# A change to a kernel

A Trainium2 kernel in raw Bass. Each change is traced through the code before it is run; then its result is given, and at the end why.

## The inputs

From the reference program:

~~~python
kernel_name = 'mk_metaformer_d1_conv_nchw512_r4_4e329b'
~~~

The reference program's inputs, by name, type and shape:

~~~text
x: float32 [4, 128, 32, 32]
L0_conv_w_scale1: float32 [32, 128, 1, 1]
L0_conv_gn1_g: float32 [32]
L0_conv_gn1_b: float32 [32]
L0_conv_w_cata: float32 [9, 32, 3, 3]
L0_conv_w_catb: float32 [9, 32, 3, 3]
L0_conv_w_catc: float32 [9, 32, 3, 3]
L0_conv_w_catd: float32 [9, 32, 3, 3]
L0_conv_w_scale2: float32 [32, 160, 1, 1]
L0_conv_gn2_g: float32 [32]
L0_conv_gn2_b: float32 [32]
L0_conv_w_scale3: float32 [128, 32, 1, 1]
L0_conv_gn3_g: float32 [128]
L0_conv_gn3_b: float32 [128]
L0_ffn_gate_w: float32 [8, 128]
L0_ffn_w1: float32 [8, 512, 128]
L0_ffn_b1: float32 [8, 512]
L0_ffn_w2: float32 [8, 128, 512]
L0_ffn_b2: float32 [8, 128]
~~~

## The kernel

This version passes the check below. Parts that the changes do not touch are left out, as marked.

~~~python
from contextlib import ExitStack
import concourse.bass as bass
import numpy as np
from concourse import mybir
from concourse.alu_op_type import AluOpType as ALU
ACT = mybir.ActivationFunctionType
F32 = mybir.dt.float32
F16 = mybir.dt.float16
I32 = mybir.dt.int32
U32 = mybir.dt.uint32
AX_X = mybir.AxisListType.X
P = 128
B, C, HH, WW = 4, 128, 32, 32
HW = HH * WW
T = B * HW
CI = 32
KK = 9
DILS = (1, 4, 8, 12)
ND = len(DILS)
PAD = max(DILS)
WP = HH + 2 * PAD
HALF = HW // 2
RH = HH // 2
PT = HW // P
TT = T // P
E, HID = 8, 512
HC = HID // P
NQ = 2 * TT
STEP = 2 * P
NJ = (2 * T + E * (STEP - 1)) // STEP
LN_C_EPS, GN_EPS, LN_T_EPS = 1e-6, 1e-5, 1e-5
SX = 2.0 ** 7
SW = 2.0 ** 8
SF = 2.0 ** 12
COLS = {}
def _cols():
    at = 0
    for name, n in (("gn", 6), ("w1", CI), ("gate", E), ("wcat", KK * ND * KK), ("w2", 5 * CI),
                    ("w3", C), ("ident", P), ("avg", P), ("group", P), ("fold", 4 * KK), ("iota8", E),
                    ("count", NJ), ("row", 1)):
        COLS[name] = (at, at + n)
        at += n
    return at
NS = _cols()
WX = {"w1": (0, HID), "w2": (HID, 2 * HID), "b1": (2 * HID, 2 * HID + HC), "b2": (2 * HID + HC, 2 * HID + HC + 1)}
NWX = WX["b2"][1]
# ... lines 47 to 49 left out
def shape_constants():
    c32 = np.zeros((P, NS - COLS["ident"][0]), np.float32)
    base = COLS["ident"][0]
    def put(name, value, rows=P):
        a, b = COLS[name]
        c32[:rows, a - base:b - base] = value
# ... lines 56 to 63 left out
    put("iota8", np.arange(E))
    put("count", np.arange(1, NJ + 1))
    put("row", np.arange(P)[:, None])
    c16 = np.zeros((P, NC16), np.float16)
# ... lines 68 to 77 left out
def build(nc, x, small, c16, experts, out):
    ctx = ExitStack()
    with ctx:
        def sb(name, shape, dt=F32):
            return ctx.enter_context(nc.sbuf_tensor(name, shape, dt))
        def sem(name):
            return ctx.enter_context(nc.semaphore(name))
        X = sb("X", [P, T])
        prm = sb("prm", [P, NS])
        k16 = sb("k16", [P, NC16], F16)
        WALL = sb("WALL", [P, E, NWX])
        SCR = sb("SCR", [P, 2 * TT * C + STEP])
        RG = sb("RG", [P, P + E])
        WC1 = sb("WC1", [P, CI])
        WCS = sb("WCS", [P, 2, KK * ND * KK], F16)
        WCB = sb("WCB", [P, KK, ND, P // 2], F16)
        W2B = sb("W2B", [P, 5, P])
        W3Z = sb("W3Z", [P, B, P])
        MV = sb("MV", [P, 4, HW])
        MSQ, VAR, LOG = MV[:, 0, :], MV[:, 1, :], MV[:, 2:4, :]
        Z = sb("Z", [P, HW])
        RX = sb("RX", [P, 2 * WP * WP])
        XD = RX[:, 0:WP * WP].rearrange("p (h w) -> p h w", w=WP)
        XP = [RX[:, (2 + i) * WP * WP // 2:(3 + i) * WP * WP // 2].bitcast(F16).rearrange("p (h w) -> p h w", w=WP)
              for i in range(2)]
        HI = [slice(0, P // 2), slice(P // 2, P)]
        LO = HI[::-1]
        XTL = RX[:, 0:TT * (C + E)].rearrange("p (t n) -> p t n", t=TT)
        st = sb("st", [P, 2, 6])
        aff = sb("aff", [P, 16])
        FE = sb("FE", [P, 2, PT * B * KK])
        mx = sb("mx", [P, ND, PT * B])
        FHL = sb("FHL", [P, ND, PT * B * KK, 2], F16)
        FT = sb("FT", [P, ND, HW], F16)
        PRF = sb("PRF", [P, 8 * HW + STEP])
        PR = PRF[:, 0:8 * HW].rearrange("p (a n) -> p a n", a=8)
        DIRECT = MV[:, 0:2, :]
        SUM1, SUM2, RING, OWN = PR[:, 0:2, :], PR[:, 2:4, :], PR[:, 4:7, :], PR[:, 7, :]
        R3 = PR[:, 0:4, :]
        NROW = C
        XN = SCR[:, TT * C:TT * C + TT * NROW].rearrange("p (t n) -> p t n", n=NROW)
        XSQ = PR[:, 0:T // HW, :].rearrange("p a n -> p (a n)")
        Y2 = Z
        Y3_BANK = (0, 2, 6, 0)
        TOKEN_BANK = (5, 2, 3)
        OHN = 16
        OHR = SCR[:, 0:TT * C].bitcast(F16).rearrange("p (m r n) -> p m r n", r=P, n=OHN)
        OHQ = PR[:, :, :].rearrange("p a n -> p (a n)")[:, 0:3 * TT * NQ].bitcast(F16).rearrange(
            "p (m v q n) -> p m v q n", v=3, q=NQ, n=OHN)
        WIDE = RX[:, TT * (C + E):2 * WP * WP].bitcast(F16)
        IOTA_R = WIDE[:, 0:P * OHN].rearrange("p (r n) -> p r n", n=OHN)
        YIN = SCR[:, 0:2 * TT * C].rearrange("p (j t c) -> p j t c", j=2, c=C)
        CMB = PR[:, 0:2, :].rearrange("p s (i n) -> p s i n", n=C)
        OUT = PR[:, 2:4, :]
# ... lines 132 to 143 left out
        q16, r16 = sb("q16", [P, 2 * TT], F16), sb("r16", [P, 2 * TT], F16)
        ge = FHL[:, :, :, :].rearrange("p d g v -> p (d g v)").bitcast(F32)[:, 0:2 * NJ * E].rearrange(
            "p (v n) -> p v n", v=2)
        at = sb("at", [P, 4, NJ])
        ati = sb("ati", [P, 2, NJ], I32)
        dst = sb("dst", [P, NQ])
        dsti = sb("dsti", [P, 3, NQ], I32)
        gates = sb("gates", [P, 2, TT])
        NR = 8
        NWE = 4
        GX = RX[:, 0:NR * C].rearrange("p (r n) -> p r n", r=NR)
        YS = RX[:, NR * C:2 * NR * C].rearrange("p (r n) -> p r n", r=NR)
        WE = RX[:, 2 * NR * C:2 * NR * C + NWE * NWX].rearrange("p (s n) -> p s n", s=NWE)
        XTA, YTA = SCR, PRF
        GF = MV[:, 2:4, :]
        GY = MV[:, 0, :].rearrange("p (s n) -> p s n", n=C)
        PS = ctx.enter_context(nc.psum_tensor("PS", [P, 8, 512], F32))
        xr = nc.dram_tensor("token_rows", [T, NROW], F32).ap()
        yr = nc.dram_tensor("expert_rows", [2 * T, C], F32).ap()
        def prm_(name):
            a, b = COLS[name]
            return prm[:, a:b]
        def k16_(name):
            a, b = C16[name]
            return k16[:, a:b]
        def bank(i, n=512):
            return PS[:, i, 0:n]
        def banks2(i):
            return PS[:, i:i + 2, :].rearrange("p a n -> p (a n)")
        def tap_view(t, d, k, r0=0, rows=HH):
            oy, ox = PAD + d * (k // 3 - 1) + r0, PAD + d * (k % 3 - 1)
            return t[:, oy:oy + rows, ox:ox + WW]
        def plane(v):
            return v.rearrange("p (h w) -> p h w", w=WW)
        small_in, c16_in = sem("small_in"), sem("c16_in")
        w_in = [sem(f"w_in{w}") for w in range(2)]
        x_in = [sem(f"x_in{b}") for b in range(B)]
        wmean_done = sem("wmean_done")
# ... lines 182 to 203 left out
        tstat_done, tvar_done, tstd_done, taff_done = sem("tstat_done"), sem("tvar_done"), sem("tstd_done"), sem("taff_done")
        xn_done, rows_out = sem("xn_done"), [sem(f"rows_out{b}") for b in range(B)]
        gsub_done, gexp_done = sem("gsub_done"), sem("gexp_done")
        mask_done, rank_done = sem("mask_done"), sem("rank_done")
        scatter_ready = sem("scatter_ready")
        zeros_done, si_done = sem("zeros_done"), sem("si_done")
        qr_done, ohr_done, ohq_done = sem("qr_done"), sem("ohr_done"), sem("ohq_done")
        dest_done, steps_done, pad_done = sem("dest_done"), sem("steps_done"), sem("pad_done")
        we_ready = sem("we_ready")
        gather_ready = sem("gather_ready")
        g_in = [sem(f"g_in{j}") for j in range(8)]
        y_out = [sem(f"y_out{j}") for j in range(8)]
        xt_done, xtc_done, h_done, gelu_done = sem("xt_done"), sem("xtc_done"), sem("h_done"), sem("gelu_done")
        y_done, yt_done, to_done, ys_done = sem("y_done"), sem("yt_done"), sem("to_done"), sem("ys_done")
        y_in = [sem(f"y_in{i}") for i in range(2 * B)]
        comb_done, ot_done, fin_done = sem("comb_done"), sem("ot_done"), sem("fin_done")
# ... lines 220 to 223 left out
        PLAN = ('SsDssEsss', 'SsDssEsss', 'SsDssEsss', 'SPsPsDsPE')
        NPR = ND * KK
        def of_kind(kinds, n):
            return sum(1 for m in range(n) if PLAN[m // KK][m % KK] in kinds)
        FB_BANK = (2, 3, 4)
        def product_buffer(n):
            d, kind = n // KK, PLAN[n // KK][n % KK]
            return {"S": SUM2[:, d % 2, :], "D": SUM1[:, d % 2, :], "E": OWN, "s": RING[:, of_kind("s", n) % 3, :],
                    "P": DIRECT[:, of_kind("P", n) % 2, :]}[kind]
        TOP = 3
        SOFTMAX_STEPS = (0, 1, 2, 3, 4, 6)
        FILTERS_AT = 2 * TOP + 8
        LOGITS_AT = (8, 9, 9, 10, 11, 12, 12, 13, 14)
        FIRST_FILTERS_AFTER = 5
        ACCUMULATE = []
# ... lines 239 to 248 left out
        def accumulated(d, what):
            return 2 + [a[1:] for a in ACCUMULATE].index((d, what, 1))
        NPAIR = NQ // 2
        OLAG, WLEAD = 1, 2
        SPILL = E - 1
        TURN_OUT_LAG = SPILL + 2
        AHEAD = 30
        def turned_by(j):
            if j < 0:
                return 2
            lead = 2 + min(3, j // 3) if j < 12 else max(2, 5 - (j - 8) // 4)
            return max(turned_by(j - 1), min(NPAIR, j + 1 + lead))
        def part(j, name):
            a, b = WX[name]
            return WE[:, j % NWE, a:b]
        def first_layer(j, c):
            at = (c % 2) * STEP
            return PS[:, 2 + 2 * (j % 2) + c // 2, at:at + STEP]
        IN, OUT_T = PS[:, 0, 0:STEP], PS[:, 1, 0:STEP]
        def second_layer(j):
            return PS[:, 6 + j % 2, 0:STEP]
        def column(engine, j):
            return nc.values_load(ati[0:1, 1, j:j + 1], engines=(engine,), min_val=0, max_val=2 * T - 1,
                                  skip_runtime_bounds_check_because="a step begins at a slot of its expert")
        def load_outputs(engine, b, h):
            t0 = b * PT + h * PT // 2
            engine.dma_start(YIN[:, :, t0:t0 + PT // 2, :].rearrange("p c t n -> p c (t n)"),
                             yr.rearrange("(p c t) n -> p c (t n)", c=2, t=TT)[:, :, t0 * C:(t0 + PT // 2) * C]
                             ).then_inc(y_in[2 * b + h], 16)
        block = ctx.enter_context(nc.Block())
        @block.sync
        def _(sp):
            sp.dma_start(prm[:, :], small).then_inc(small_in, 16)
            for b in (1, 3):
                sp.dma_start(X[:, b * HW:(b + 1) * HW], x[b]).then_inc(x_in[b], 16)
            sp.dma_start(WALL[:, 0:E // 2, :], experts[:, 0:E // 2, :]).then_inc(w_in[0], 16)
            for b in range(B):
                sp.wait_ge(xn_done, PT * (b + 1))
                sp.dma_start(xr[b * HW:(b + 1) * HW, :].rearrange("(i p) n -> p i n", p=P),
                             XN[:, b * PT:(b + 1) * PT, :]).then_inc(rows_out[b], 16)
            for j in range(NR):
                sp.wait_ge(y_out[j], 16 * ((NQ - 1 - j) // NR + 1))
# ... lines 291 to 300 left out
        def _(pool):
# ... lines 302 to 313 left out
            def chain(ins):
                steps[0] += 1
                ins.then_inc(pool_step, 1)
                pool.wait_ge(pool_step, steps[0])
# ... lines 318 to 345 left out
            for b in range(B):
                pool.wait_ge(rows_out[b], 16)
            def gather(q):
                if q >= NR and q % 2 == 0:
                    pool.wait_ge(xt_done, (q - NR) // 2 + 1)
                    pool.sem_inc(pool_held, 1)
                nc.gpsimd.indirect_dma_start(GX[:, q % NR, :], None, xr, bass.IndirectOffsetOnAxis(
                    ap=dsti[:, 1, q:q + 1].bitcast(U32), axis=0)).then_inc(g_in[q % NR], 16)
            def scatter(q):
                if q % 2 == 0:
                    pool.wait_ge(ys_done, q // 2 + 1)
                    pool.sem_inc(pool_held, 1)
                nc.gpsimd.indirect_dma_start(yr, bass.IndirectOffsetOnAxis(ap=dsti[:, 2, q:q + 1].bitcast(U32), axis=0),
                                             YS[:, q % NR, :], None).then_inc(y_out[q % NR], 16)
            pool.wait_ge(gather_ready, 1)
            pool.sem_inc(pool_held, 1)
            for q in range(NQ + AHEAD):
                if q < NQ:
                    gather(q)
                if q == AHEAD:
                    pool.wait_ge(scatter_ready, 1)
                    pool.sem_inc(pool_held, 1)
                if q >= AHEAD:
                    scatter(q - AHEAD)
        @block.scalar
        def _(act):
            steps = [0]
            def inverse_std(out_, var, done):
                steps[0] += 1
                nc.scalar.activation(out_, var, ACT.Ln).then_inc(ln_done, 1)
                act.wait_ge(ln_done, steps[0])
                nc.scalar.activation(out_, out_, ACT.Exp, scale=-0.5).then_inc(done, 1)
# ... lines 378 to 380 left out
            act.dma_start(k16[:, :], c16).then_inc(c16_in, 16)
            act.dma_start(WALL[:, E // 2:E, :], experts[:, E // 2:E, :]).then_inc(w_in[1], 16)
            for b in range(B):
                act.wait_ge(x_in[b], 16)
# ... lines 385 to 400 left out
            nc.scalar.activation(XP[1][(r,) + inner], plane(Z[r, :]), ACT.Relu,
                                 bias=aff[r, 7:8], scale=aff[r, 6:7]).then_inc(xh_done, 1)
            def evacuate_logits(d):
                act.wait_ge(logit_done, d + 1)
                if d >= 2:
                    act.wait_ge(tlog_done, d - 1)
                for h in range(2):
                    nc.scalar.activation(LOG[:, d % 2, h * HALF:(h + 1) * HALF], PS[:, h, :],
                                         ACT.Copy, scale=1.0 / (SX * SW)).then_inc(log_done, 1)
            def exponential(d):
                act.wait_ge(fsub_done, d + 1)
                nc.scalar.activation(FE[:, d % 2, :], FE[:, d % 2, :], ACT.Exp).then_inc(fexp_done, 1)
                act.wait_ge(fn_done, d + 1)
                nc.scalar.activation(FHL[:, d, :, 0], FE[:, d % 2, :], ACT.Copy).then_inc(fhi_done, 1)
            def evacuate_filters(d):
                act.wait_ge(ft_done, d + 1)
                nc.scalar.activation(FT[0:8 * KK, d, :], PS[0:8 * KK, 5, :].bitcast(F16), ACT.Copy).then_inc(ftc_done, 1)
            for d in range(ND):
                evacuate_logits(d)
                exponential(d)
                evacuate_filters(d)
            act.wait_ge(gn2v_done, 1)
            inverse_std(aff[:, 3:4], aff[:, 1:2], gn2s_done)
            act.wait_ge(gn2a_done, 1)
            nc.scalar.activation(Y2[:, :], banks2(6), ACT.Relu, bias=aff[:, 5:6], scale=aff[:, 4:5]).then_inc(y2_done, 1)
            def relu3(images):
                part = slice(images[0], images[-1] + 1)
                act.wait_ge(gn3v_done, images[-1] + 1)
                inverse_std(mv3[:, 5, part], mv3[:, 4, part], gn3s_done)
                act.wait_ge(gn3a_done, images[-1] + 1)
                for b in images:
                    nc.scalar.activation(R3[:, b, :], banks2(Y3_BANK[b]), ACT.Relu,
                                         bias=mv3[:, 8, b:b + 1], scale=mv3[:, 7, b:b + 1]).then_inc(r3_done, 1)
            def evacuate_tokens(b, groups=range(PT // 2)):
                for g in (b * PT // 2 + i for i in groups):
                    act.wait_ge(tok_done, g + 1)
                    nc.scalar.activation(XTL[:, 2 * g:2 * g + 2, :].rearrange("p a n -> p (a n)"),
                                         PS[:, TOKEN_BANK[g % 3], 0:2 * (C + E)], ACT.Copy).then_inc(tokc_done, 1)
            def token_scale(b):
                act.wait_ge(tvar_done, b + 1)
                inverse_std(gw[:, 0, b * PT:(b + 1) * PT], ts[:, 1, b * PT:(b + 1) * PT], tstd_done)
            def token_norm(b, tiles=range(PT)):
                act.wait_ge(taff_done, b + 1)
                for t in (b * PT + i for i in tiles):
                    nc.scalar.activation(XN[:, t, 0:C], XTL[:, t, 0:C], ACT.Identity, bias=nb[:, t:t + 1],
                                         scale=rN[:, t:t + 1]).then_inc(xn_done, 1)
            relu3((0, 1, 2))
            evacuate_tokens(0)
            relu3((3,))
            evacuate_tokens(1)
            token_scale(0)
            evacuate_tokens(2)
            for i in range(PT // 2):
                evacuate_tokens(3, (i,))
                token_norm(0, (2 * i, 2 * i + 1))
            for b in range(1, B):
                token_scale(b)
                token_norm(b)
            act.wait_ge(gscale_done, 1)
            nc.scalar.activation(gw[:, 3, :], gw[:, 2, :], ACT.Exp).then_inc(gexp_done, 1)
            act.wait_ge(gscale_done, 2)
            nc.scalar.activation(gw[:, 4, :], gw[:, 4, :], ACT.Ln).then_inc(gexp_done, 1)
            act.wait_ge(gexp_done, 2)
            nc.scalar.activation(gates[:, 0, :], gw[:, 4, :], ACT.Exp, scale=-1.0).then_inc(gates_done, 1)
            for m in range(2 * TT // OHN):
                act.wait_ge(oh_done, m + 1)
                nc.scalar.activation(OHQ[:, m, 1, :, :], OHQ[:, m, 2, :, :], ACT.Copy, scale=prm_("row")).then_inc(ohp_done, 1)
            nc.scalar.preload_act_table_set("gelu_and_others")
            def turned(k):
                act.wait_ge(xt_done, k + 1)
                nc.scalar.activation(XTA[:, k * STEP:(k + 1) * STEP], IN, ACT.Copy).then_inc(xtc_done, 1)
            def gelu(j):
                act.wait_ge(h_done, j + 1)
                for c in range(HC):
                    last = nc.scalar.activation(GF[:, j % 2, c * STEP:(c + 1) * STEP], first_layer(j, c),
                                                ACT.Gelu, bias=part(j, "b1")[:, c:c + 1])
                last.then_inc(gelu_done, 1)
            for k in range(turned_by(-1)):
                turned(k)
            for j in range(NJ):
                gelu(j)
                for k in range(turned_by(j - 1), turned_by(j)):
                    turned(k)
            act.wait_ge(gates_done, 2)
            for j in range(NR):
                act.wait_ge(y_out[j], 16 * ((NQ - 1 - j) // NR + 1))
            for b in range(B):
                load_outputs(act, b, 1)
            for b in range(B):
                for h in range(2):
                    n = 2 * b + h
                    act.wait_ge(y_in[n], 16)
                    if n >= 2:
                        act.wait_ge(comb_done, n - 1)
                    for i in range(PT // 2):
                        t = b * PT + h * PT // 2 + i
                        last = nc.scalar.activation(GY[:, (n % 2) * PT // 2 + i, :], YIN[:, 0, t, :], ACT.Copy,
                                                    scale=gates[:, 0, t:t + 1])
                    last.then_inc(gated_done, 1)
        @block.vector
        def _(dve):
            steps = [0]
            def chain(ins):
                steps[0] += 1
                ins.then_inc(dve_step, 1)
                dve.wait_ge(dve_step, steps[0])
            nc.vector.memset(XTA[:, 2 * T:2 * T + STEP], 0.0).then_inc(pad_done, 1)
            dve.wait_ge(small_in, 16)
            a, g = COLS["w1"][0], COLS["gate"][0]
            nc.vector.tensor_copy(RG[:, 0:P], prm_("ident"))
            dve.wait_ge(wmean_done, 1)
            nc.vector.tensor_tensor(WC1[:, :], prm_("w1"), bank(7, CI), ALU.subtract).then_inc(wc_ready, 1)
            nc.vector.tensor_tensor(RG[:, P:P + E], prm_("gate"), PS[:, 7, CI:CI + E], ALU.subtract).then_inc(wc_ready, 1)
            chain(nc.vector.tensor_scalar(WCS[:, 0, :], prm_("wcat"), SW, None, ALU.mult))
            chain(nc.vector.scalar_tensor_tensor(WCS[:, 1, :], prm_("wcat"), SW, WCS[:, 0, :], ALU.mult, ALU.subtract))
            dve.wait_ge(zero_done, 6)
            for b in range(B):
                rows = slice(b * CI, (b + 1) * CI)
                for s in range(2):
                    o = 2 * KK * s + KK * (b % 2)
                    nc.vector.tensor_copy(WCB[rows, :, :, o:o + KK], WCS[rows, s, :].rearrange(
                        "p (t d k) -> p t d k", t=KK, d=ND)).then_inc(wcb_ready, 1)
                w2 = prm_("w2").rearrange("p (s o) -> p s o", s=5)
                nc.vector.tensor_copy(W2B[rows, 0, b * CI:(b + 1) * CI], w2[rows, 0, :]).then_inc(w2b_ready, 1)
                nc.vector.tensor_scalar(W2B[rows, 1:5, b * CI:(b + 1) * CI], w2[rows, 1:5, :], 1.0 / SF, None,
                                        ALU.mult).then_inc(w2b_ready, 1)
                nc.vector.tensor_copy(W3Z[rows, b, :], prm_("w3")[rows, :]).then_inc(w3z_ready, 1)
            for h in range(2):
                s = slice(h * HALF, (h + 1) * HALF)
                dve.wait_ge(mean2_done, h + 1)
                dve.wait_ge(msq_done, h + 1)
                nc.vector.scalar_tensor_tensor(VAR[:, s], bank(4 + h), LN_C_EPS, MSQ[:, s], ALU.add,
                                               ALU.subtract).then_inc(var_done, 1)
            for h in range(2):
                s = slice(h * HALF, (h + 1) * HALF)
                dve.wait_ge(std_done, h + 1)
                dve.wait_ge(u_done, h + 1)
                chain(nc.vector.tensor_tensor(Z[:, s], bank(2 + h), MSQ[:, s], ALU.mult))
                chain(nc.vector.bn_stats(st[:, h, :], Z[:, s]))
            gn = prm_("gn")
            chain(nc.vector.bn_aggr(aff[:, 0:2], st[:, :, :].rearrange("p a b -> p (a b)")))
            nc.vector.tensor_scalar(aff[:, 1:2], aff[:, 1:2], GN_EPS, None, ALU.add).then_inc(gvar_done, 1)
            dve.wait_ge(gstd_done, 1)
            chain(nc.vector.tensor_tensor(aff[:, 4:5], aff[:, 3:4], gn[:, 0:1], ALU.mult))
            chain(nc.vector.tensor_tensor(aff[:, 5:6], aff[:, 4:5], aff[:, 0:1], ALU.mult))
            chain(nc.vector.tensor_tensor(aff[:, 5:6], gn[:, 1:2], aff[:, 5:6], ALU.subtract))
            nc.vector.tensor_scalar(aff[:, 6:8], aff[:, 4:6], SX, None, ALU.mult).then_inc(gaff_done, 1)
            dve.wait_ge(xd_done, 1)
            inner = (slice(PAD, PAD + HH), slice(PAD, PAD + WW))
            chain(nc.vector.tensor_scalar(XP[0][(HI[0],) + inner], XD[(HI[0],) + inner], SX, None, ALU.mult))
            for i in range(2):
                if i == 1:
                    dve.wait_ge(xh_done, 1)
                r = (HI[i],) + inner
                nc.vector.scalar_tensor_tensor(XP[i][(LO[i],) + inner], XD[r], SX, XP[i][r], ALU.mult,
                                               ALU.subtract).then_inc(xl_done, 1)
            def softmax(d, step):
                tl = PS[:, 5, 0:PT * B * KK].rearrange("p (g k) -> p g k", k=KK)
                fe = FE[:, d % 2, :].rearrange("p (g k) -> p g k", k=KK)
# ... lines 560 to 611 left out
            def channel_stats(b):
                dve.wait_ge(y3_done, b + 1)
                for h in range(2):
                    last = nc.vector.bn_stats(st3[:, b, h, :], bank(Y3_BANK[b] + h))
                chain(last)
                chain(nc.vector.bn_aggr(mv3[:, 0:2, b], st3[:, b, :, :].rearrange("p a b -> p (a b)")))
            def channel_squares(a, b):
                m = mv3[:, :, a:b]
                chain(nc.vector.tensor_tensor(m[:, 2, :], m[:, 0, :], m[:, 0, :], ALU.mult))
                nc.vector.tensor_tensor(m[:, 1, :], m[:, 1, :], m[:, 2, :], ALU.add).then_inc(gs_done, b - a)
            def group_norm3(a, b):
                m = mv3[:, :, a:b]
                dve.wait_ge(gm_done, b)
                chain(nc.vector.tensor_copy(m[:, 2:4, :], bank(4, 2 * (b - a)).rearrange("p (v b) -> p v b", v=2)))
                chain(nc.vector.tensor_tensor(m[:, 4, :], m[:, 2, :], m[:, 2, :], ALU.mult))
                nc.vector.scalar_tensor_tensor(m[:, 4, :], m[:, 3, :], GN_EPS, m[:, 4, :], ALU.add,
                                               ALU.subtract).then_inc(gn3v_done, b - a)
                dve.wait_ge(gn3s_done, 1 + (a > 0))
                chain(nc.vector.tensor_scalar(m[:, 7, :], m[:, 5, :], gn[:, 4:5], None, ALU.mult))
                chain(nc.vector.tensor_tensor(m[:, 8, :], m[:, 7, :], m[:, 2, :], ALU.mult))
                nc.vector.tensor_scalar(m[:, 8, :], m[:, 8, :], -1.0, gn[:, 5:6], ALU.mult,
                                        ALU.add).then_inc(gn3a_done, b - a)
            def residual(b):
                s = slice(b * HW, (b + 1) * HW)
                dve.wait_ge(r3_done, b + 1)
                nc.vector.tensor_tensor(X[:, s], X[:, s], R3[:, b, :], ALU.add).then_inc(x1_done[b], 1)
            def token_stats(b):
                for i in range(PT):
                    if i % 2 == 0:
                        dve.wait_ge(tokc_done, (b * PT + i) // 2 + 1)
                    last = nc.vector.bn_stats(st4[:, b * PT + i, :], XTL[:, b * PT + i, 0:C])
                last.then_inc(tstat_done, 1)
# ... lines 644 to 655 left out
            def te(v):
                return v.rearrange("p (t e) -> p t e", e=E)
# ... lines 658 to 664 left out
                def wide(v):
                    return v[:, a:b].unsqueeze(2).to_broadcast([P, n, E])
                def largest(L, top, first, onehot):
                    chain(nc.vector.tensor_reduce(top[:, a:b], L, AX_X, ALU.max))
                    chain(nc.vector.tensor_tensor(eq[:, a:b, :], L, wide(top), ALU.is_equal))
                    chain(nc.vector.scalar_tensor_tensor(code[:, a:b, :], eq[:, a:b, :], -float(E), i8, ALU.mult, ALU.add))
                    chain(nc.vector.tensor_reduce(first[:, a:b], code[:, a:b, :], AX_X, ALU.min))
                    chain(nc.vector.tensor_tensor(onehot[:, a:b, :], code[:, a:b, :], wide(first), ALU.is_equal))
                dve.wait_ge(tokc_done, b // 2)
                raw = XTL[:, a:b, C:C + E]
                largest(raw, gw[:, 1, :], gw[:, 6, :], oh1)
                chain(nc.vector.scalar_tensor_tensor(L[:, a:b, :], oh1[:, a:b, :], -1e30, raw, ALU.mult, ALU.add))
                largest(L[:, a:b, :], gw[:, 5, :], gw[:, 6, :], oh2)
            nc.vector.memset(zeros, 0.0).then_inc(zeros_done, 1)
            nc.vector.memset(before[:, 0:1], 0.0).then_inc(zeros_done, 1)
            choose(0, 2 * PT)
            token_stats(2)
            choose(2 * PT, TT)
            et = "p (e t) -> p t e"
            nc.vector.tensor_tensor(mask16[:, :].rearrange(et, e=E), oh1, oh2, ALU.add).then_inc(mask_done, 1)
            nc.vector.tensor_tensor(gw[:, 2, :], gw[:, 5, :], gw[:, 1, :], ALU.subtract).then_inc(gsub_done, 1)
            token_stats(3)
            dve.wait_ge(rank_done, 1)
            dve.wait_ge(zeros_done, 2)
            chain(nc.vector.tensor_tensor_scan(before[:, 1:], bank(1, E * TT), zeros, 0.0, ALU.add, ALU.max))
            by_e = lambda v: v.rearrange("p (e t) -> p e t", e=E)
            begin, ends = by_e(before[:, :-1])[:, :, 0], by_e(before[:, 1:])[:, :, TT - 1]
            chain(nc.vector.tensor_tensor(sl, before[:, :-1], bank(0, E * TT), ALU.add))
            for c, oh in enumerate((oh1, oh2)):
                chain(nc.vector.tensor_tensor(code, oh, sl.rearrange(et, e=E), ALU.mult))
                chain(nc.vector.tensor_reduce(slot[:, c * TT:(c + 1) * TT], code, AX_X, ALU.add))
            chain(nc.vector.tensor_copy(si[:, 0, :], slot[:, :]))
            chain(nc.vector.tensor_scalar(si[:, 1, :], si[:, 0, :], 7, None, ALU.arith_shift_right))
            nc.vector.tensor_scalar(si[:, 2, :], si[:, 0, :], P - 1, None, ALU.bitwise_and).then_inc(si_done, 1)
            nc.vector.tensor_copy(q16[:, :], si[:, 1, :]).then_inc(qr_done, 1)
            dve.wait_ge(si_done, 1)
            nc.vector.tensor_copy(r16[:, :], si[:, 2, :]).then_inc(qr_done, 1)
            dve.wait_ge(qr_done, 2)
            dve.wait_ge(wide_done, 1)
            for m in range(2 * TT // OHN):
                s = slice(m * OHN, (m + 1) * OHN)
                def over(v, k):
                    return v.unsqueeze(1).to_broadcast([P, k, OHN])
                nc.vector.tensor_tensor(OHQ[:, m, 2, :, :], IOTA_R[:, 0:NQ, :], over(q16[:, s], NQ),
                                        ALU.is_equal).then_inc(oh_done, 1)
                nc.vector.tensor_tensor(OHR[:, m, :, :], IOTA_R, over(r16[:, s], P), ALU.is_equal).then_inc(ohr_done, 1)
                dve.wait_ge(oh_done, m + 1)
                nc.vector.tensor_tensor(OHQ[:, m, 0, :, :], OHQ[:, m, 2, :, :], over(k16_("iota")[:, s], NQ),
                                        ALU.mult).then_inc(ohq_done, 1)
            size, nst, tend, short = (e8[:, k, :] for k in range(4))
            chain(nc.vector.tensor_tensor(size, ends, begin, ALU.subtract))
            chain(nc.vector.tensor_scalar(e8i[:, 0, :], size, float(STEP - 1), None, ALU.add))
            chain(nc.vector.tensor_scalar(e8i[:, 1, :], e8i[:, 0, :], 8, None, ALU.arith_shift_right))
            chain(nc.vector.tensor_copy(nst, e8i[:, 1, :]))
            chain(nc.vector.tensor_tensor_scan(tend, nst, nst, 0.0, ALU.add, ALU.max))
            chain(nc.vector.scalar_tensor_tensor(short, nst, -float(STEP), size, ALU.mult, ALU.add))
            step = at[:, 0, :]
            chain(nc.vector.tensor_scalar(step, prm_("count"), tend[:, E - 1:E], -1.0, ALU.min, ALU.add))
            past, gone = (ge[:, v, :].rearrange("p (q e) -> p q e", e=E) for v in range(2))
            chain(nc.vector.tensor_tensor(past, step.unsqueeze(2).to_broadcast([P, NJ, E]),
                                          tend.unsqueeze(1).to_broadcast([P, NJ, E]), ALU.is_ge))
            chain(nc.vector.tensor_tensor(gone, past, short.unsqueeze(1).to_broadcast([P, NJ, E]), ALU.mult))
            chain(nc.vector.tensor_reduce(at[:, 1, :], past, AX_X, ALU.add))
            chain(nc.vector.tensor_reduce(at[:, 2, :], gone, AX_X, ALU.add))
            nc.vector.tensor_scalar(ati[:, 0, :], at[:, 1, :], float(E - 1), None, ALU.min).then_inc(steps_done, 1)
            nc.vector.scalar_tensor_tensor(ati[:, 1, :], step, float(STEP), at[:, 2, :], ALU.mult, ALU.add).then_inc(steps_done, 1)
            dve.wait_ge(dest_done, 1)
            chain(nc.vector.tensor_copy(dst[:, :], PS[:, 4, NQ:2 * NQ]))
            chain(nc.vector.scalar_tensor_tensor(dsti[:, 0, :], bank(4, NQ), float(P), dst[:, :], ALU.mult, ALU.add))
            nc.vector.tensor_scalar(dsti[:, 1, :], dsti[:, 0, :], T - 1, None, ALU.bitwise_and).then_inc(gather_ready, 1)
            nc.vector.scalar_tensor_tensor(dsti[:, 2, :], dst[:, :], float(2 * TT), bank(4, NQ), ALU.mult,
                                           ALU.add).then_inc(scatter_ready, 1)
            def finish(j):
                dve.wait_ge(y_done, j + 1)
                if j >= 1:
                    dve.wait_ge(yt_done, j)
                s = column(mybir.EngineType.DVE, j)
                nc.vector.tensor_scalar(YTA[:, bass.ds(s, STEP)], second_layer(j), part(j, "b2"), None,
                                        ALU.add).then_inc(yt_done, 1)
            def turned_out(k):
                s = 2 * k % NR
                dve.wait_ge(to_done, k + 1)
                if 2 * k >= NR:
                    for r in (s, s + 1):
                        dve.wait_ge(y_out[r], 16 * (2 * k // NR))
                nc.vector.tensor_copy(YS[:, s:s + 2, :].rearrange("p r n -> p (r n)"), OUT_T).then_inc(ys_done, 1)
            def take_expert(j):
                if j >= NWE:
                    dve.wait_ge(yt_done, j - NWE + 1)
                e = nc.values_load(ati[0:1, 0, j:j + 1], engines=(mybir.EngineType.DVE,), min_val=0, max_val=E - 1,
                                   skip_runtime_bounds_check_because="a minimum with E - 1 bounds it")
                nc.vector.tensor_copy(WE[:, j % NWE, :], WALL[:, bass.ds(e, 1), :].rearrange("p e n -> p (e n)")).then_inc(we_ready, 1)
            for w in range(2):
                dve.wait_ge(w_in[w], 16)
            dve.wait_ge(steps_done, 2)
            for b in range(B):
                dve.wait_ge(rows_out[b], 16)
            for j in range(WLEAD):
                take_expert(j)
            for j in range(NJ + OLAG):
                if j >= OLAG:
                    finish(j - OLAG)
                if 0 <= j - TURN_OUT_LAG < NPAIR:
                    turned_out(j - TURN_OUT_LAG)
                if j + WLEAD < NJ:
                    take_expert(j + WLEAD)
            for k in range(NJ + OLAG - TURN_OUT_LAG, NPAIR):
                turned_out(k)
            dve.wait_ge(gates_done, 2)
            for b in range(B + 1):
                if b < B:
                    if b >= 2:
                        dve.wait_ge(ot_done, 2 * (b - 1))
                    for h in range(2):
                        dve.wait_ge(y_in[2 * b + h], 16)
                        dve.wait_ge(gated_done, 2 * b + h + 1)
                        for i in range(PT // 2):
                            t = b * PT + h * PT // 2 + i
                            last = nc.vector.scalar_tensor_tensor(CMB[:, b % 2, h * PT // 2 + i, :], YIN[:, 1, t, :],
                                                                  gates[:, 1, t:t + 1], GY[:, h * PT // 2 + i, :],
                                                                  ALU.mult, ALU.add)
                        last.then_inc(comb_done, 1)
                if b >= 1:
                    c = b - 1
                    if c >= 2:
                        dve.wait_ge(out_done[c - 2], 32)
                    for h in range(2):
                        dve.wait_ge(ot_done, 2 * c + h + 1)
                        nc.vector.tensor_tensor(OUT[:, c % 2, h * HALF:(h + 1) * HALF], bank(2 * (c % 2) + h),
                                                X[:, c * HW + h * HALF:c * HW + (h + 1) * HALF], ALU.add).then_inc(fin_done, 1)
        @block.tensor
        def _(pe):
            pe.wait_ge(small_in, 16)
            nc.tensor.matmul(bank(7, CI + E), prm_("avg"), prm[:, COLS["w1"][0]:COLS["gate"][1]],
                             start=True, stop=True).then_inc(wmean_done, 1)
            def per_image(first_bank, lhs, rhs, done, wait=None):
                for h in range(2):
                    for b in range(B):
                        if wait:
                            wait(b)
                        last = nc.tensor.matmul(PS[b * CI:(b + 1) * CI, first_bank + h, :], lhs,
                                                rhs[:, b * HW + h * HALF:b * HW + (h + 1) * HALF], start=True, stop=True)
                    last.then_inc(done, 1)
            per_image(0, prm_("avg")[:, 0:CI], X, mean_done, lambda b: pe.wait_ge(x_in[b], 16))
            per_image(4, prm_("avg")[:, 0:CI], XSQ, msq_done, lambda b: pe.wait_ge(xsq_done, b + 1))
            pe.wait_ge(wc_ready, 1)
            per_image(2, WC1[:, :], X, u_done)
            def keep_busy(n, b):
                for _ in range(n):
                    nc.tensor.matmul(bank(b), k16_("ident"), k16_("sel")[:, 0:HALF], start=True, stop=True)
            def logits(d, tap):
                if tap == 0 and d >= 1:
                    pe.wait_ge(log_done, 2 * d)
                for h in range(2):
                    for i, t in enumerate(XP):
                        if d == 0 and tap == 0 and h == 0:
                            pe.wait_ge(xl_done, i + 1)
                        last = nc.tensor.matmul(PS[i * (P // 2):(i + 1) * (P // 2), h, :], WCB[:, tap, d, :],
                                                tap_view(t, DILS[d], tap, h * RH, RH), start=(tap == 0), stop=(tap == KK - 1))
                if tap == KK - 1:
                    last.then_inc(logit_done, 1)
            def turn_logits(d, i):
                if i % (PT // 2) == 0:
                    pe.wait_ge(log_done, 2 * d + 1 + (i > 0))
                    if d >= 1:
                        pe.wait_ge(ftc_done, d)
                last = nc.tensor.matmul(PS[:, 5, i * B * KK:(i + 1) * B * KK], LOG[:, d % 2, i * P:(i + 1) * P],
                                        prm_("fold"), start=True, stop=True)
                if i == PT - 1:
                    last.then_inc(tlog_done, 1)
            def turn_filters(d):
                pe.wait_ge(fhl_done, d + 1)
                w = 2 * B * KK
                for i in range(PT):
                    last = nc.tensor.transpose(PS[0:w, 5, i * (P // 2):(i + 1) * (P // 2)].bitcast(F16),
                                               FHL[:, d, :, :].rearrange("p a b -> p (a b)")[:, i * w:(i + 1) * w],
                                               k16_("ident"))
                last.then_inc(ft_done, 1)
            def spread(g):
                n, h = g // 2, g % 2
                d, k = n // KK, n % KK
                if k == 0 and h == 0:
                    pe.wait_ge(ftc_done, d + 1)
                if g >= 3:
                    pe.wait_ge(prod_done, g - 2)
                nc.tensor.matmul(bank(FB_BANK[g % 3]), k16_("sel")[0:8 * KK, k * P:(k + 1) * P],
                                 FT[0:8 * KK, d, h * HALF:(h + 1) * HALF], start=True, stop=True).then_inc(fb_done, 1)
            def accumulate(d, what, h):
                if what == "S":
                    pe.wait_ge(ring_used, of_kind("s", (d + 1) * KK))
                    source = SUM2[:, d % 2, :]
                elif what == "D":
                    pe.wait_ge(own_used, d + 1)
                    source = SUM1[:, d % 2, :]
                else:
                    pe.wait_ge(prod_done, 2 * what + h + 1)
                    source = product_buffer(what)
                nc.tensor.matmul(bank(6 + h), W2B[:, 1 + d, :], source[:, h * HALF:(h + 1) * HALF], start=False,
                                 stop=(d, what, h) == [a[1:] for a in ACCUMULATE if a[3] == h][-1]).then_inc(acc_done, 1)
# ... lines 864 to 895 left out
            def third_conv(b):
                if b == 0:
                    pe.wait_ge(w3z_ready, B)
                    pe.wait_ge(y2_done, 1)
                    pe.wait_ge(prod_done, 2 * NPR)
                if b == 3:
                    pe.wait_ge(r3_done, 1)
                for h in range(2):
                    last = nc.tensor.matmul(bank(Y3_BANK[b] + h), W3Z[:, b, :], Y2[:, h * HALF:(h + 1) * HALF],
                                            start=True, stop=True)
                last.then_inc(y3_done, 1)
            def group_means(a, b):
                pe.wait_ge(gs_done, b)
                nc.tensor.matmul(bank(4, 2 * (b - a)), prm_("group"), mv3[:, 0:2, a:b],
                                 start=True, stop=True).then_inc(gm_done, b - a)
            def tokens(b):
                pe.wait_ge(x1_done[b], 1)
                for g in range(b * PT // 2, (b + 1) * PT // 2):
                    if g == 1:
                        pe.wait_ge(r3_done, 2)
                    if g >= 3:
                        pe.wait_ge(tokc_done, g - 2)
                    for i in range(2):
                        t = 2 * g + i
                        last = nc.tensor.matmul(PS[:, TOKEN_BANK[g % 3], i * (C + E):(i + 1) * (C + E)],
                                                X[:, t * P:(t + 1) * P], RG[:, :], start=True, stop=True)
                    last.then_inc(tok_done, 1)
            for b in range(3):
                third_conv(b)
            keep_busy(10, 5)
            group_means(0, 3)
            keep_busy(12, 5)
            third_conv(3)
            tokens(0)
            group_means(3, 4)
            for b in range(1, B):
                tokens(b)
            pe.wait_ge(mask_done, 1)
            nc.tensor.matmul(bank(0, E * TT), k16_("before"), mask16[:, :], start=True, stop=True)
            nc.tensor.matmul(bank(1, E * TT), k16_("ones"), mask16[:, :], start=True, stop=True).then_inc(rank_done, 1)
            for n in range(2 * TT):
                m = n // OHN
                if n % OHN == 0:
                    for ready in (ohp_done, ohr_done, ohq_done):
                        pe.wait_ge(ready, m + 1)
                last = nc.tensor.matmul(bank(4, 2 * NQ), OHR[:, m, :, n % OHN], OHQ[:, m, 0:2, :, n % OHN],
                                        start=(n == 0), stop=(n == 2 * TT - 1))
            last.then_inc(dest_done, 1)
            keep_busy(16, 7)
            def turn_in(k):
                if k >= 1:
                    pe.wait_ge(xtc_done, k)
                for i in range(2):
                    q = 2 * k + i
                    pe.wait_ge(g_in[q % NR], 16 * (q // NR + 1))
                    last = nc.tensor.transpose(IN[:, i * P:(i + 1) * P], GX[:, q % NR, :], prm_("ident"))
                last.then_inc(xt_done, 1)
            def hidden(j):
                pe.wait_ge(we_ready, j + 1)
                pe.wait_ge(xtc_done, min(j + 1, NPAIR))
                s = column(mybir.EngineType.PE, j)
                for c in range(HC):
                    last = nc.tensor.matmul(first_layer(j, c), part(j, "w1")[:, c * P:(c + 1) * P],
                                            XTA[:, bass.ds(s, STEP)], start=True, stop=True)
                last.then_inc(h_done, 1)
            def output(j):
                pe.wait_ge(gelu_done, j + 1)
                if j >= 2:
                    pe.wait_ge(yt_done, j - 1)
                for c in range(HC):
                    last = nc.tensor.matmul(second_layer(j), part(j, "w2")[:, c * C:(c + 1) * C],
                                            GF[:, j % 2, c * STEP:(c + 1) * STEP], start=(c == 0), stop=(c == HC - 1))
                last.then_inc(y_done, 1)
            def turn_out(k):
                pe.wait_ge(yt_done, min(k + SPILL + 1, NJ))
                if k >= 1:
                    pe.wait_ge(ys_done, k)
                for i in range(2):
                    q = 2 * k + i
                    last = nc.tensor.transpose(OUT_T[:, i * P:(i + 1) * P], YTA[:, q * P:(q + 1) * P], prm_("ident"))
                last.then_inc(to_done, 1)
            pe.wait_ge(pad_done, 1)
            pe.wait_ge(steps_done, 2)
            for k in range(turned_by(-1)):
                turn_in(k)
            for j in range(NJ + OLAG):
                if j < NJ:
                    hidden(j)
                if j >= OLAG:
                    output(j - OLAG)
                if 0 <= j - TURN_OUT_LAG < NPAIR:
                    turn_out(j - TURN_OUT_LAG)
                if j < NJ:
                    for k in range(turned_by(j - 1), turned_by(j)):
                        turn_in(k)
            for k in range(NJ + OLAG - TURN_OUT_LAG, NPAIR):
                turn_out(k)
            for b in range(B):
                if b >= 2:
                    pe.wait_ge(fin_done, 2 * (b - 1))
                for h in range(2):
                    pe.wait_ge(comb_done, 2 * b + h + 1)
                    for i in range(PT // 2):
                        last = nc.tensor.transpose(PS[:, 2 * (b % 2) + h, i * P:(i + 1) * P],
                                                   CMB[:, b % 2, h * PT // 2 + i, :], prm_("ident"))
                    last.then_inc(ot_done, 1)
def kernel(**inputs):
    import concourse.bacc as _bacc
    from concourse.bass_utils import run_bass_kernel_spmd as _run
    a = {k.replace("L0_", ""): np.asarray(v) for k, v in inputs.items()}
    rep = lambda v: np.tile(v, (B, 1))
    col = lambda v, n: np.tile(v.reshape(-1, 1), (n, 1))
    wcat = np.stack([a[f"conv_w_cat{s}"].reshape(KK, CI, KK).transpose(1, 2, 0) for s in "abcd"], 2)
    c32, c16 = shape_constants()
    small = np.concatenate([
        col(a["conv_gn1_g"], B), col(a["conv_gn1_b"], B), col(a["conv_gn2_g"], B), col(a["conv_gn2_b"], B),
        col(a["conv_gn3_g"], 1), col(a["conv_gn3_b"], 1),
        a["conv_w_scale1"].reshape(CI, C).T, a["ffn_gate_w"].T,
        rep(wcat.reshape(CI, -1)),
        rep(a["conv_w_scale2"].reshape(CI, 5, CI).transpose(2, 1, 0).reshape(CI, -1)),
        rep(a["conv_w_scale3"].reshape(C, CI).T),
        c32], 1)
    arrays = {
        "x": a["x"].reshape(B, C, HW), "small": small, "c16": c16,
        "experts": np.concatenate([
            a["ffn_w1"].transpose(2, 0, 1),
            a["ffn_w2"].reshape(E, C, HC, P).transpose(3, 0, 2, 1).reshape(P, E, HID),
            a["ffn_b1"].reshape(E, HC, P).transpose(2, 0, 1),
            a["ffn_b2"].T.reshape(C, E, 1)], 2),
    }
    arrays = {k: np.ascontiguousarray(v) for k, v in arrays.items()}
    nc = _bacc.Bacc("TRN2", target_bir_lowering=False, num_devices=1)
    aps = {k: nc.dram_tensor(k, v.shape, mybir.dt.from_np(v.dtype), kind="ExternalInput").ap() for k, v in arrays.items()}
    out = nc.dram_tensor("out", [B, C, HW], F32, kind="ExternalOutput").ap()
    build(nc, out=out, **aps)
    r = _run(nc, [arrays], core_ids=[0])
    return r.results[0]["out"].reshape(B, C, HH, WW)
~~~

## The check

Each version is built for the chip and then run in the instruction-level simulator with its race detector on. The run must end, and the outputs must be finite and agree with the reference within bounds. A version can fail by a data race, a semaphore race, a deadlock, NaN or inf, wrong values, a read of memory that it has not written, or a refusal by the build. The simulator fills memory that was never written with NaN and refuses most reads of bytes that still belong to an earlier tile. The race detector takes semaphore waits and drains, with what follows from them, as order. Queue order serves between TensorE's matmuls and transposes, except in the row-tile case below; on another engine it does not order a compute instruction's write after an earlier compute instruction's read, whatever the distance. It also counts as data races, when nothing orders them, two engines on one PSUM bank and 32-partition quadrant, reads included; two matmuls from different row tiles of one tiling mode into one bank and quadrant; and two Pool instructions in which different Q7 cores both read or both write the same 16 partitions, the cores being counted from each operand's start partition. A wait on an engine's compute instruction covers its earlier compute instructions. Most reads of SBUF or PSUM bytes last written under another tensor's name are refused, padding included.

## Change 1, to the kernel above

~~~diff
--- before.py
+++ after.py
@@ -475,10 +475,27 @@
                     last = nc.scalar.activation(GF[:, j % 2, c * STEP:(c + 1) * STEP], first_layer(j, c),
                                                 ACT.Gelu, bias=part(j, "b1")[:, c:c + 1])
                 last.then_inc(gelu_done, 1)
+            def take_expert(j):
+                if j >= NWE:
+                    act.wait_ge(yt_done, j - NWE + 1)
+                e = nc.values_load(ati[0:1, 0, j:j + 1], engines=(mybir.EngineType.Activation,), min_val=0, max_val=E - 1,
+                                   skip_runtime_bounds_check_because="a minimum with E - 1 bounds it")
+                nc.scalar.activation(WE[:, j % NWE, :], WALL[:, bass.ds(e, 1), :].rearrange("p e n -> p (e n)"),
+                                     ACT.Copy).then_inc(we_ready, 1)
+            for w in range(2):
+                act.wait_ge(w_in[w], 16)
+            act.wait_ge(steps_done, 2)
+            for b in range(B):
+                act.wait_ge(rows_out[b], 16)
+            for j in range(WLEAD):
+                take_expert(j)
             for k in range(turned_by(-1)):
                 turned(k)
             for j in range(NJ):
+                act.wait_ge(we_ready, j + 1)
                 gelu(j)
+                if j + WLEAD < NJ:
+                    take_expert(j + WLEAD)
                 for k in range(turned_by(j - 1), turned_by(j)):
                     turned(k)
             act.wait_ge(gates_done, 2)
@@ -748,26 +765,12 @@
                     for r in (s, s + 1):
                         dve.wait_ge(y_out[r], 16 * (2 * k // NR))
                 nc.vector.tensor_copy(YS[:, s:s + 2, :].rearrange("p r n -> p (r n)"), OUT_T).then_inc(ys_done, 1)
-            def take_expert(j):
-                if j >= NWE:
-                    dve.wait_ge(yt_done, j - NWE + 1)
-                e = nc.values_load(ati[0:1, 0, j:j + 1], engines=(mybir.EngineType.DVE,), min_val=0, max_val=E - 1,
-                                   skip_runtime_bounds_check_because="a minimum with E - 1 bounds it")
-                nc.vector.tensor_copy(WE[:, j % NWE, :], WALL[:, bass.ds(e, 1), :].rearrange("p e n -> p (e n)")).then_inc(we_ready, 1)
-            for w in range(2):
-                dve.wait_ge(w_in[w], 16)
             dve.wait_ge(steps_done, 2)
-            for b in range(B):
-                dve.wait_ge(rows_out[b], 16)
-            for j in range(WLEAD):
-                take_expert(j)
             for j in range(NJ + OLAG):
                 if j >= OLAG:
                     finish(j - OLAG)
                 if 0 <= j - TURN_OUT_LAG < NPAIR:
                     turned_out(j - TURN_OUT_LAG)
-                if j + WLEAD < NJ:
-                    take_expert(j + WLEAD)
             for k in range(NJ + OLAG - TURN_OUT_LAG, NPAIR):
                 turned_out(k)
             dve.wait_ge(gates_done, 2)
@@ -976,6 +979,7 @@
                 last.then_inc(to_done, 1)
             pe.wait_ge(pad_done, 1)
             pe.wait_ge(steps_done, 2)
+            pe.wait_ge(scatter_ready, 1)
             for k in range(turned_by(-1)):
                 turn_in(k)
             for j in range(NJ + OLAG):
~~~

### Trace

1. Hunks in order.
 - Scalar block, after `gelu`: a new `take_expert(j)` loads `e` from `ati[0:1, 0, j:j + 1]` on Activation and copies `WALL` expert e to `WE[:, j % NWE, :]` by `ACT.Copy`, raising `we_ready`. Waits on `w_in[0..1]`, `steps_done` 2 and `rows_out[0..3]` come first, then `take_expert(0)` and `take_expert(1)`.
 - Scalar loop: `act.wait_ge(we_ready, j + 1)` before `gelu(j)`, and `take_expert(j + WLEAD)` after it, before `turned`.
 - Vector block: its `take_expert`, the `w_in` and `rows_out` waits and the calls go. `steps_done` 2 stays.
 - Tensor block: `pe.wait_ge(scatter_ready, 1)` before the first `turn_in`.

2. Sizes. NWX = 512+512+4+1 = 1029. WP = 56, so RX holds 6272 columns. GX is RX 0:1024, YS 1024:2048, WE 2048:6164. XTL is RX 0:4352; WIDE starts at 4352, and IOTA_R (2048 fp16) takes 4352:5376. WE slots 0 to 3 begin at 2048, 3077, 4106 and 5135. No allocation grows. NJ = (8192 + 2040)//256 = 39, NQ = 64, NPAIR = 32.

3. Can ACT's first WE write overtake readers of XTL? DVE reads XTL in `token_stats` and in `choose`, all before the `steps_done` increments, so ACT's wait for 2 covers them. ACT reads XTL itself in `token_norm`, and queue order does not order a write after an earlier read. The closing chain is `xn_done` 8(b+1), then SP's row DMA, then `rows_out[b]`, which ACT awaits for all four b. It covers the last token_norm too.

4. IOTA_R is hit by slots 2 and 3. DVE reads it in the OHQ and OHR comparisons, before `steps_done`; DVE had awaited `wide_done` for its writer. The old copy also stood behind DVE's `dest_done` wait, which ACT now lacks. PE's reads awaited there are OHR in SCR and OHQ in PRF, neither in RX. Slots 2 and 3 are first written at m = 2 and 3 anyway, after `gelu(0)`, hence after PE's OHR and OHQ matmuls. The Pool lines are partly left out; no printed line shows Pool reading RX here.

5. Is the copy legal and exact on ACT? Both operands are SBUF fp32, one contiguous row of 1029. The Trainium skill (ScalarE: Activation LUTs) gives fp32 internal compute and has copy as filler in every table set, so the preloaded gelu set serves. `ati` row 0 is written by the first `steps_done` instruction, complete at 2. Both `w_in` waits cover WALL, its second half coming from ACT's own DMA.

6. Slot reuse. `take_expert(m)` for m ≥ 4 waits `yt_done` m − 3, so `finish(m-4)` is complete. m = 4: issued at j = 2, waits yt_done 1. `finish(0)` has read b2 and had awaited `y_done` 1; `output(0)` had read w2 after `hidden(0)` read w1 and after `gelu_done` 1; gelu(0)'s b1 reads precede that increment. So the earlier ACT bias reads, both PE reads, the DVE read and the old ACT write of slot 0 are all ordered. m = 38 at j = 36 waits 35, the same relation.

7. Readers of new data. PE: `hidden(j)` waits `we_ready` j + 1. DVE: `finish(j)` reads b2 with only `y_done` j + 1, but that follows output(j), after hidden(j)'s wait. ACT: the bias has its own added wait. That increment is already issued: take_expert(j) ran at trip j − 2, or before the loop for 0 and 1. Only ACT increments `we_ready`, 39 times, so no other increment can meet the waits.

8. Does ACT deadlock now? At trip j it waits for finish(j−2) before `turned`. Output(j−2) is in PE trip j−1, before hidden(j), and gelu(j) has already needed h_done j + 1; so output(j−2) is issued and its gelu is done. DVE must get through turned_out(j−11), which precedes finish(j−2). It needs turn_out(j−11) in PE trip j−2, with yt_done min(j−3, 39), earlier in DVE's own order.

9. The Pool leg of that loop: turned_out(k) waits `y_out[s]` 16·(2k//8), last for scatters 2k−8 and 2k−7. Pool reaches scatter(2k−7) after gather(2k+23), which needs xt_done from its even partner: gather(2k+22) waits k + 8. For k = j − 11 that is xt_done j − 3. `turned_by` at trip j−1 is at least j + 2 until capped at 32, so those turns came in earlier PE and ACT trips. Middle trip j = 20: turned_out(9) needs xt_done 17, available since turned_by(19) ≥ 22. For late trips gathers end at 63 and only scatters remain: at j = 36, turned_out(25) needs scatter 43, whose YS came from turned_out(21). No cycle.

10. Start-up: ACT blocks on steps_done before `turned(0)`. DVE's work up to steps_done needs ACT's printed increments only from earlier code. PE's `scatter_ready` needs `dest_done`, whose matmuls precede the wait on PE, and `ohp_done`, issued earlier on ACT. It closes.

11. PSUM bank 4. DVE reads it for `dst` and `dsti` 0 and 2. `hidden(1)` writes banks 4 and 5. Formerly `we_ready` from DVE came after those reads; now ACT can raise it sooner. The added `scatter_ready` wait sits on the last bank-4 reader, and a wait covers earlier ones. Without it this would be a conflict; with it closed.

12. Other banks. IN is bank 0, read by DVE for `sl` before steps_done, which PE awaits. Banks 2, 3 and 5 held tokens read by ACT; hidden(0) waits we_ready 1, raised later on ACT. hidden(j+2) refills gelu(j)'s banks after output(j) awaited gelu_done j + 1.

13. Waits lost on DVE. `rows_out` guarded YS (RX 1024:2048) against ACT's XTL reads. turned_out writes YS after `to_done`, following hidden(0)'s `we_ready`, following ACT's rows_out waits. DVE's own older XTL reads are covered by the same chain, through steps_done. YTA writes in PRF follow `y_done`, behind the PE reads of OHQ. XTA writes over XN by `turned(k)`, k ≥ 16, come after rows_out on ACT. DVE no longer touches WALL, so `w_in` is not needed there.

14. No fault follows from the printed lines. The riskiest new access is the ACT write of a WE slot over its readers, closed by `act.wait_ge(yt_done, j - NWE + 1)`; the next is hidden(1) on bank 4, closed by `pe.wait_ge(scatter_ready, 1)`. What remains is the unprinted Pool part and register loading on ACT. The forecast is a pass.

Verdict before the run: it passes the check (chance of passing: 88 in 100).

### Result

The version passed the check. It also gave the right result on a Trainium2 chip.

## Why change 1 passed

A near version failed with a data race:

~~~text
PsumBankConflict: PSUM bank conflict (core 0): PE WRITE(PS) and the earlier DVE READ(PS) both use PSUM bank 4, partitions 0-31, and nothing orders them: the earlier instruction is DVE instruction #277 and engine PE is only synchronized with DVE instructions through #276.
Prior Instruction I-2277 : DVE TensorScalarPtr out=[dt.int32@dsti_set+128:[[192, 128], [1, 64]]] in=[dt.float32@dst_set:[[64, 128], [1, 64]], 64, dt.float32@PS_set+2048:[[4096, 128], [1, 64]]] op0=AluOpType.mult reverse0=False op1=AluOpType.add reverse1=False apply_transpose=False is_tensor_scalar_addr=False is_scalar_tensor_tensor=True is_tensor_tensor_scan=False negate_second_output=False  update:S[scatter_ready]++1
[cut]
~~~

From that version to this one:

~~~diff
--- before.py
+++ after.py
@@ -980,4 +980,5 @@
             pe.wait_ge(pad_done, 1)
             pe.wait_ge(steps_done, 2)
+            pe.wait_ge(scatter_ready, 1)
             for k in range(turned_by(-1)):
                 turn_in(k)
~~~

The fragile place is PSUM bank 4. DVE reads it for `dst`, `dsti[:, 0, :]` and, last, `dsti[:, 2, :]`, the instruction that raises `scatter_ready`. `hidden(1)` writes `first_layer(1, c)` into banks 4 and 5. Before the change `take_expert` stood on DVE after all those reads, so PE's `we_ready` wait covered them. With `take_expert` on Activation, the latest DVE work that the first two `we_ready` increments await is `steps_done`, which DVE raises before the bank 4 reads.

In the near version the message names DVE #277, the `scatter_ready` instruction, as the read and says PE is ordered only through #276. By the code #276 is the `gather_ready` instruction, likely reached through Pool's gathers and `g_in`. The added `pe.wait_ge(scatter_ready, 1)` waits on #277 itself, ahead of every `hidden`. The rule is the check's and the PSUM page's: two engines on one bank and quadrant need order, whatever the bytes. On the chip an overlap would raise `PSUM_COLLISION`; the near version is not run there.

The move itself holds because `act.wait_ge(yt_done, j - NWE + 1)` frees each WE slot after its readers, `act.wait_ge(rows_out[b], 16)` covers ACT's own older XTL reads, and the new `we_ready` wait orders the write before GELU's bias read, as `h_done` already does through `hidden(j)`'s own `we_ready` wait. The wait cycles stay open, and the runs ended.

The trace in hindsight. The forecast was right. Step 11 decided it: it names bank 4, `hidden(1)`, the lost `we_ready` order and the wait that restores it, as the near version's message confirms. The recount agrees: NJ is 39, WE ends at column 6164, slots 2 and 3 overlap IOTA_R, `take_expert(38)` waits for 35, and `we_ready` is raised 39 times. Step 4 rested partly on left-out Pool lines. Step 14 left open that part and the register load on ACT; the pass settles both for the check, and the right result was also obtained on the chip.

To carry over. When a copy moves to another engine, list every earlier access on the old engine that its semaphore also ordered, writes and PSUM reads included, and find a wait that covers the last of them before another engine's next conflicting access to those bytes or that bank.
